# A change to a kernel

A Trainium2 kernel in Tile for eight cores. Each change is traced through the code before it is run; then its result is given, and at the end why.

## The inputs

From the reference program:

~~~python
kernel_name = 'mk_macaron_d1_jaxref_r4_f99b67'
~~~

The reference program's inputs, by name, type and shape, before any split over the cores:

~~~text
L0_attn_x: bfloat16 [4, 1024, 512]
L0_attn_Wq: bfloat16 [512, 512]
L0_attn_bq: bfloat16 [512]
L0_attn_Wk: bfloat16 [128, 512]
L0_attn_bk: bfloat16 [128]
L0_attn_Wv: bfloat16 [128, 512]
L0_attn_bv: bfloat16 [128]
L0_attn_Wo: bfloat16 [512, 512]
L0_attn_bo: bfloat16 [512]
L0_ffn_w_gate_up: bfloat16 [4096, 512]
L0_ffn_w_proj: bfloat16 [512, 2048]
~~~

## The kernel

This version passes the check below.

~~~python
import numpy as np
import ml_dtypes
import concourse.bass as bass
from concourse import mybir
from concourse.masks import make_identity
from concourse.kernels.custom_comms.mesh import (
    tile_mesh_allgather_device,
    tile_mesh_alltoall_device,
)
BF = mybir.dt.bfloat16
F32 = mybir.dt.float32
I32 = mybir.dt.int32
ACT = mybir.ActivationFunctionType
OP = mybir.AluOpType
AX = mybir.AxisListType
G8 = [list(range(8))]
CORES = ("core_a", "core_b", "hbm")
NB = 4
LN_EPS = 1e-5
RMS_EPS = 1.1920928955078125e-07
SQRT_MAGIC = float(0x1FBD1DF5)
EXP_SCALE = 0.25
SUM_MIN, SUM_MAX = 1e-32, 1e36
SHIFT = 4.0
M_BUFS = 3
def input_shard_spec():
    return {
        "L0_attn_x": (None, CORES, None),
        "L0_ffn_w_gate_up": (CORES, None),
        "L0_ffn_w_proj": (None, CORES),
    }
def _tables():
    pos = np.arange(1024, dtype=np.float64)[:, None]
    inv = 1.0 / 10000.0 ** (np.arange(0, 16, 2, dtype=np.float64) / 16)
    ang = pos * inv[None, :]
    c, s = np.cos(ang), np.sin(ang)
    rope = np.concatenate([c, c, -s, s], axis=1).astype(np.float32)
    k = np.arange(128)
    row = np.zeros(32)
    row[1:17], row[17:31] = 0.5, 0.125
    row[[8, 16]] = 1.0
    same = k[:, None] // 32 == k[None, :] // 32
    mask = (same * (k[None, :] % 32 == 0) * row[k % 32][:, None]).astype(ml_dtypes.bfloat16)
    keep = (k % 32 <= 16).astype(np.float32)[:, None]
    return rope, mask, keep
class Model:
    def __init__(self):
        self.pe = self.pool = self.act = self.dve = 0.0
        self.ready, self.used, self.slots = {}, {}, {}
        self.held = set()
    def hold(self, tile):
        self.held.add(tile[:].tensor.name)
    def drop(self, *tiles):
        for t in tiles:
            self.held.discard(t[:].tensor.name)
    def until(self, n):
        return 1e9 if n in self.held else self.used[n]
    def name(self, ap):
        return getattr(getattr(ap, "tensor", None), "name", None)
    def alloc(self, key, bufs, tile):
        n = tile[:].tensor.name
        slots = self.slots.setdefault(key, [])
        if len(slots) < bufs:
            slots.append(n)
            self.used[n] = 0.0
        else:
            old = min(slots, key=self.until)
            slots[slots.index(old)] = n
            self.used[n] = self.used[old]
        self.ready[n] = 0.0
    def free_at(self, key, bufs):
        slots = self.slots.get(key, [])
        return 0.0 if len(slots) < bufs else min(self.until(o) for o in slots)
    def at(self, out, ins):
        t = 0.0
        for a in ins:
            t = max(t, self.ready.get(self.name(a), 0.0))
        return max(t, self.used.get(self.name(out), 0.0) if self.ready.get(self.name(out)) == 0.0 else 0.0)
    def put(self, eng, dur, out, ins):
        t = self.at(out, ins)
        t = max(t, getattr(self, eng))
        setattr(self, eng, t + dur)
        self.done(t + dur, out, ins)
    def done(self, end, out, ins):
        for a in ins:
            n = self.name(a)
            if n in self.used:
                self.used[n] = max(self.used[n], end + 0.1)
        n = self.name(out)
        if n:
            self.ready[n] = max(self.ready.get(n, 0.0), end + 0.15)
            self.used[n] = max(self.used.get(n, 0.0), end + 0.1)
class Eng:
    def __init__(self, model, eng, real):
        self.model, self.eng, self.real = model, eng, real
    def cost(self, meth, out, ins):
        n = 1
        for d in out.shape[1:]:
            n *= d
        m = 1
        for a in ins:
            k = 1
            for d in a.shape[1:]:
                k *= d
            m = max(m, k)
        if self.eng == "pe":
            return 0.014 + n * 0.00049 if meth == "matmul" else 0.066
        if self.eng == "act":
            return 0.05 + n * 0.00084
        if self.eng == "pool":
            if n == 1:
                return 0.505
            return 0.08 + n * (0.0021 if meth == "tensor_tensor" else 0.0011)
        n = max(n, m)
        bf = all(a.dtype == BF for a in [out, *ins])
        sb = all(a.space != bass.MemoryType.PSUM for a in [out, *ins])
        per = 0.00104
        if bf and meth == "tensor_tensor" and sb:
            per /= 2
        elif bf and meth in ("tensor_copy", "tensor_scalar"):
            per /= 4 if sb else 2
        return 0.09 + n * per
    def __getattr__(self, meth):
        fn = getattr(self.real, meth)
        def call(*args, **kw):
            r = fn(*args, **kw)
            aps = [a for a in [*args, *kw.values()] if hasattr(a, "tensor") and hasattr(a, "shape")]
            out, ins = aps[0], [a for a in aps[1:]]
            self.model.put(self.eng, self.cost(meth, out, ins), out, ins)
            return r
        return call
class Pool:
    def __init__(self, model, real, name, bufs):
        self.model, self.real, self.name, self.bufs = model, real, name, bufs
    def tile(self, shape, dtype, name, tag=None, bufs=None):
        kw = {}
        if tag:
            kw["tag"] = tag
        if bufs:
            kw["bufs"] = bufs
        t = self.real.tile(shape, dtype, name=name, **kw)
        self.model.alloc((self.name, tag or name), bufs or self.bufs, t)
        return t
class NC:
    pass
def run_now(gen):
    while True:
        try:
            next(gen)
        except StopIteration as e:
            return e.value
class Kern:
    def __init__(self, tc, ins, outs):
        self.tc, self.ins, self.out = tc, ins, outs[0]
        self.model = m = Model()
        self.raw = tc.nc
        self.nc = nc = NC()
        nc.inline_tensor, nc.sync = tc.nc.inline_tensor, tc.nc.sync
        nc.tensor = Eng(m, "pe", tc.nc.tensor)
        nc.scalar = Eng(m, "act", tc.nc.scalar)
        nc.vector = Eng(m, "dve", tc.nc.vector)
        nc.gpsimd = Eng(m, "pool", tc.nc.gpsimd)
    def bank_key(self):
        m = self.model
        c = [(m.free_at(("pm", "M"), M_BUFS), "M")]
        if not (self.attending or self.prepared):
            c += [(m.free_at(("pp", t), 1), t) for t in ("S0", "S1")]
            c += [(m.free_at(("pa", "AV"), 1), "AV")]
        return min(c)
    def bank(self, shape, dtype, name):
        tag = self.bank_key()[1]
        pool = {"M": self.pm, "AV": self.pa}.get(tag, self.pp)
        t = pool.tile(shape, dtype, name=name, tag=tag)
        self.model.hold(t)
        return t
    def arrives(self, src, dst, dur, barrier=0.8):
        m = self.model
        t = m.at(dst[:], [src[:]])
        t = max(t, m.pool + barrier)
        m.pool = t + 0.1
        m.done(t + 0.1, src[:], [src[:]])
        m.ready[m.name(dst[:])] = t + dur + 1.9
    def setup(self):
        nc, tc, ins, sp = self.nc, self.tc, self.ins, self.sp
        rope_np, mask_np, keep_np = _tables()
        rope_d = nc.inline_tensor(rope_np, name="rope_tab")
        keep_d = nc.inline_tensor(keep_np, name="keep_tab")
        mask_d = nc.inline_tensor(mask_np, name="mask_tab")
        self.x0 = sp.tile([128, 512], BF, name="x0")
        self.x = sp.tile([128, NB - 1, 512], BF, name="x")
        self.idt = sp.tile([128, 128], BF, name="idt")
        make_identity(self.raw, self.idt[:])
        xin = ins["L0_attn_x"].rearrange("b p d -> p b d")
        gu = ins["L0_ffn_w_gate_up"].rearrange("(c p) d -> p c d", p=128)
        self.wnat = []
        for c in range(4):
            w = self.wk.tile([128, 512], BF, name="wnat", tag="wn", bufs=4)
            nc.sync.dma_start(out=w[:], in_=gu[:, c])
            self.wnat.append(w)
        self.pnat = self.wk.tile([128, 4, 256], BF, name="pnat", tag="p", bufs=5)
        self.raw.gpsimd.dma_start(out=self.x0[:], in_=ins["L0_attn_x"][0])
        self.raw.gpsimd.dma_start(
            out=self.pnat[:], in_=ins["L0_ffn_w_proj"].rearrange("(t p) h -> p t h", p=128)
        )
        nc.sync.dma_start(out=self.x[:], in_=xin[:, 1:4, :])
        self.mask = sp.tile([128, 128], BF, name="mask")
        self.rope = sp.tile([128, 32], F32, name="rope")
        self.bqkv = sp.tile([128, 768], BF, name="bqkv")
        self.bo = sp.tile([128, 512], BF, name="bo")
        self.anat = sp.tile([128, 10, 512], BF, name="anat", tag="big", bufs=2)
        nc.sync.dma_start(
            out=self.anat[:, 0:4, :], in_=ins["L0_attn_Wq"].rearrange("(t p) d -> p t d", p=128)
        )
        nc.sync.dma_start(out=self.anat[:, 4, :], in_=ins["L0_attn_Wk"][:, :])
        nc.sync.dma_start(out=self.anat[:, 5, :], in_=ins["L0_attn_Wv"][:, :])
        nc.sync.dma_start(out=self.bqkv[:, 0:512], in_=ins["L0_attn_bq"][:].partition_broadcast(128))
        nc.sync.dma_start(out=self.bqkv[:, 512:640], in_=ins["L0_attn_bk"][:].partition_broadcast(128))
        nc.sync.dma_start(out=self.bqkv[:, 640:768], in_=ins["L0_attn_bv"][:].partition_broadcast(128))
        nc.sync.dma_start(out=self.bo[:], in_=ins["L0_attn_bo"][:].partition_broadcast(128))
        pid = nc.sync.partition_id()
        nc.sync.dma_start(out=self.rope[:], in_=rope_d[bass.ds(pid * 128, 128), :])
        nc.sync.dma_start(out=self.mask[:], in_=mask_d[:, :])
        self.keep = sp.tile([128, 1], F32, name="keep")
        nc.sync.dma_start(out=self.keep[:], in_=keep_d[:, :])
        nc.sync.dma_start(
            out=self.anat[:, 6:10, :], in_=ins["L0_attn_Wo"].rearrange("(t p) d -> p t d", p=128)
        )
        self.ones = sp.tile([128, 1], BF, name="ones")
        nc.vector.memset(self.ones[:], 1.0)
        self.mhalf = sp.tile([128, 1], F32, name="mhalf")
        nc.vector.memset(self.mhalf[:], -0.5)
        self.send = []
    def send_buffer(self):
        nc = self.nc
        t = self.sp.tile([128, 8, 288], BF, name=f"send{len(self.send)}")
        nc.gpsimd.memset(t[:], 0.0)
        nc.gpsimd.memset(
            t[:, :, 128:256].rearrange("p r (i d) -> p r i d", d=32)[:, :, :, 0:1], 1.0
        )
        nc.gpsimd.memset(t[:, :, 256:257], 1.0)
        nc.gpsimd.memset(
            t[:, :, 0:128].rearrange("p r (i d) -> p r i d", d=32)[:, :, :, 0:1], SHIFT
        )
        self.send.append(t)
    def quant(self, n):
        nc, wk = self.nc, self.wk
        if n < 4:
            w, gs, pat = self.wnat[n][:], (8, 64), "p (g e) -> p g e"
            kw, kg = dict(e=64), None
        else:
            w, gs, pat = self.pnat[:, :, (n - 4) * 128 : (n - 3) * 128], (4, 2, 64), "p (t g e) -> p t g e"
            kw, kg = dict(e=64, g=2), dict(g=2)
        def big(t):
            return t.rearrange(pat, **kw)
        def small(t):
            return t[:].rearrange("p (t g) -> p t g", **kg) if kg else t[:]
        def bc(t):
            v = small(t)
            return v.unsqueeze(len(v.shape)).to_broadcast([128, *gs])
        wv = w.rearrange("p (g e) -> p g e", e=64) if n < 4 else w.rearrange("p t (g e) -> p t g e", e=64)
        pair = wk.tile([128, 2, 512], BF, name="q_aw", tag="p", bufs=5)
        aw, sg = pair[:, 0], pair[:, 1]
        nc.scalar.activation(big(aw), wv, ACT.Abs)
        nc.scalar.activation(big(sg), wv, ACT.Sign)
        ab = wk.tile([128, 8], F32, name="q_ab")
        nc.vector.tensor_reduce(small(ab), big(aw), AX.X, OP.add)
        s = wk.tile([128, 8], BF, name="q_s")
        nc.vector.tensor_scalar(s[:], ab[:], 1.0 / 64, 1e-8, OP.mult, OP.max)
        hs = wk.tile([128, 8], BF, name="q_hs")
        nc.vector.tensor_scalar(hs[:], s[:], 0.5, None, OP.mult)
        two = wk.tile([128, 2, 512], BF, name="q_two", tag="x2n", bufs=3)
        ss, mk = two[:, 0], two[:, 1]
        nc.gpsimd.tensor_tensor(big(ss), big(sg), bc(s), OP.mult)
        nc.vector.tensor_tensor(big(mk), big(aw), bc(hs), OP.is_gt)
        return mk, ss
    def g_weights(self):
        tc, nc = self.tc, self.nc
        q = {n: self.quant(n) for n in range(2)}
        self.wg = [self.sp.tile([128, 8, 512], BF, name=f"wg{c}") for c in range(4)]
        self.wp = [self.sp.tile([128, 8, 512], BF, name=f"wp{c}") for c in range(2)]
        dst = self.wg + self.wp
        with tc.collective(
            replica_groups=G8, shared_outs=[d[:] for d in dst], sems=6, stream="w"
        ) as cc:
            for n in range(6):
                qq = self.wk.tile([128, 512], BF, name="q_q", tag="xn", bufs=4)
                nc.vector.tensor_tensor(qq[:], q[n][0], q[n][1], OP.mult)
                if n + 2 < 6:
                    q[n + 2] = self.quant(n + 2)
                yield Y([qq], m=True)
                ps = self.bank([128, 4, 128], BF, name="tp")
                for k in range(4):
                    nc.tensor.transpose(ps[:, k, :], qq[:, k * 128 : (k + 1) * 128], self.idt[:])
                snd = self.wk.tile([128, 512], BF, name="w_snd", bufs=2)
                nc.scalar.copy(snd[:], ps[:].rearrange("p a b -> p (a b)"))
                self.model.drop(ps)
                yield Y([snd])
                cc.remote_dma_broadcast_einops(
                    dst[n][:], snd[:], remote_sem=cc.sems[n], repeat="R p f -> S p R f"
                )
                cc.wait_inc(cc.sems[n], 16, acquire=[dst[n][:]])
                self.arrives(snd, dst[n], 2.9, 0.0)
                arr = self.model.ready
                k0, k1 = dst[n][:].tensor.name, dst[n - 1][:].tensor.name
                if n:
                    arr[k0] = max(arr[k0], arr[k1] + 2.95)
        self.weights_done = True
        self.send_buffer()
    def g_attn_weights(self, lo, hi, at):
        nc, sp = self.nc, self.sp
        yield Y([], at=at)
        for t in range(lo, hi):
            ps = self.bank([128, 4, 128], BF, name="tp")
            for k in range(4):
                nc.tensor.transpose(
                    ps[:, k, :], self.anat[:, t, k * 128 : (k + 1) * 128], self.idt[:]
                )
            dst = (
                self.wqkv[:, :, t * 128 : (t + 1) * 128]
                if t < 6
                else self.wo[:, :, (t - 6) * 128 : (t - 5) * 128]
            )
            yield Y([ps])
            nc.scalar.copy(dst, ps[:])
            self.model.drop(ps)
            self.aw += 1
            yield Y([], m=True)
    def rsqrt(self, v, name):
        r = self.st.tile([128, 1], F32, name=name)
        self.nc.gpsimd.tensor_tensor(r[:], v, self.mhalf[:], OP.pow)
        return r[:]
    def ln(self, src):
        nc = self.nc
        st = self.st.tile([128, 6], F32, name="ln_st")
        nc.vector.bn_stats(st[:], src)
        mv = self.st.tile([128, 2], F32, name="ln_mv")
        nc.vector.bn_aggr(mv[:], st[:])
        ve = self.st.tile([128, 1], F32, name="ln_ve")
        nc.vector.tensor_scalar(ve[:], mv[:, 1:2], LN_EPS, None, OP.add)
        return mv, self.rsqrt(ve[:], "ln_r")
    def ln_apply(self, src, mv, r):
        nc = self.nc
        xn = self.wk.tile([128, 512], BF, name="xn", tag="xn", bufs=4)
        nc.vector.tensor_scalar(xn[:], src, mv[:, 0:1], r, OP.subtract, OP.mult)
        return xn
    def g_transT(self, xn, name):
        nc = self.nc
        yield Y([xn], m=True)
        ps = self.bank([128, 4, 128], BF, name="tp")
        for k in range(4):
            nc.tensor.transpose(ps[:, k, :], xn[:, k * 128 : (k + 1) * 128], self.idt[:])
        yield Y([ps])
        xt = self.wk.tile([128, 4, 128], BF, name=name, bufs=4)
        self.evacuate(xt[:], ps[:])
        self.model.drop(ps)
        return xt
    def warm(self, n):
        ps = self.bank([128, 512], F32, name="warm")
        for _ in range(n):
            self.nc.tensor.matmul(
                ps[:], lhsT=self.idt[:], rhs=self.wo[:, 0, :], start=True, stop=True
            )
        self.model.drop(ps)
    def evacuate(self, dst, src):
        if self.attending:
            self.nc.vector.tensor_copy(dst, src)
        else:
            self.nc.scalar.copy(dst, src)
    def g_chunk(self, xt, c, hf, res):
        nc = self.nc
        gu = self.bank([128, 2, 256], F32, name="gu")
        for half in range(2):
            for r in range(2):
                R = hf * 2 + r
                o = gu[:, half, r * 128 : (r + 1) * 128]
                for k in range(4):
                    nc.tensor.matmul(
                        o,
                        lhsT=self.wg[c][:, half * 4 + R, k * 128 : (k + 1) * 128],
                        rhs=xt[:, k, :],
                        start=k == 0,
                        stop=k == 3,
                    )
                if (half, r) != (1, 1):
                    yield Y([])
        self.spawn(self.g_gate(gu, c, hf, res))
    def g_gate(self, gu, c, hf, res):
        nc = self.nc
        yield Y([gu])
        th = self.wk.tile([128, 256], BF, name="th", bufs=4)
        silu = not self.started
        if silu:
            nc.scalar.activation(th[:], gu[:, 0, :], ACT.Silu)
        else:
            nc.scalar.activation(th[:], gu[:, 0, :], ACT.Tanh, scale=0.5)
        yield Y([th])
        h = self.wk.tile([128, 2, 128], BF, name="h", bufs=16)
        hv = h[:].rearrange("p a b -> p (a b)")
        if silu:
            nc.vector.scalar_tensor_tensor(hv, th[:], 2.0, gu[:, 1, :], OP.mult, OP.mult)
        else:
            a = self.wk.tile([128, 256], BF, name="a", bufs=3)
            nc.vector.scalar_tensor_tensor(a[:], th[:], 1.0, gu[:, 0, :], OP.add, OP.mult)
            nc.vector.tensor_tensor(hv, a[:], gu[:, 1, :], OP.mult)
        self.model.drop(gu)
        e = res[2 * c + hf] = [c, hf, h, None]
        yield Y([h])
        sq = self.wk.tile([128, 2, 128], BF, name="sq", bufs=16)
        nc.gpsimd.tensor_tensor(sq[:], h[:], h[:], OP.mult)
        e[3] = sq
    def spawn(self, gen):
        if self.fallback:
            run_now(gen)
        else:
            self.state.append([gen, next(gen), self.rank - 0.5])
            self.state.sort(key=lambda e: e[2])
    def g_ffn_up(self, src, res, warm=0):
        yield Y([], gate=lambda: self.ffns < 2)
        self.ffns += 1
        mv, r = self.ln(src)
        if warm:
            self.warm(warm)
        yield Y([r])
        xn = self.ln_apply(src, mv, r)
        xt = yield from self.g_transT(xn, "xnT")
        for c in range(4):
            for hf in range(2):
                yield Y([xt], m=True, gate=lambda: len(self.wg) > c and self.has(self.wg[c]))
                yield Y([xt, self.wg[c]], m=True)
                yield from self.g_chunk(xt, c, hf, res)
    def g_scale(self, res):
        nc = self.nc
        yield Y(lambda: [e[3] for e in res], m=True, gate=lambda: all(e and e[3] for e in res))
        ss = self.bank([128, 1], F32, name="ss")
        n = 0
        for c, hf, h, sq in res:
            for r in range(2):
                nc.tensor.matmul(
                    ss[:], lhsT=sq[:, r, :], rhs=self.ones[:], start=n == 0, stop=n == 15
                )
                n += 1
        yield Y([ss])
        v = self.st.tile([128, 1], F32, name="rms_v")
        nc.vector.tensor_scalar(v[:], ss[:], 4.0 / 2048, 16 * RMS_EPS, OP.mult, OP.add)
        self.model.drop(ss)
        yield Y([v])
        res.append(self.rsqrt(v[:], "rms_r"))
    def g_ffn_down(self, src, dst, res, parts=1, after=None):
        nc = self.nc
        yield Y([], gate=lambda: len(self.wp) > 1 and self.has(self.wp[1]))
        yield Y([*self.wp], m=True, gate=lambda: not self.y_busy and res[5])
        self.y_busy = True
        w = 512 // parts
        for part in range(parts):
            cols = slice(part * w, (part + 1) * w)
            y = self.bank([128, w], F32, name="y")
            for n in range(8):
                yield Y(lambda n=n: [res[n][2]], gate=lambda n=n: res[n])
                c, hf, h, sq = res[n]
                for r in range(2):
                    t = 4 * (hf * 2 + r) + c
                    nc.tensor.matmul(
                        y[:],
                        lhsT=h[:, r, :],
                        rhs=self.wp[t % 2][:, t // 2, cols],
                        start=n == 0 and r == 0,
                        stop=n == 7 and r == 1,
                    )
                    if r == 0:
                        yield Y([])
                if n == 5 and part == 0:
                    self.spawn(self.g_scale(res))
            yield Y(lambda: [y, res[8]], gate=lambda: len(res) > 8)
            nc.vector.scalar_tensor_tensor(dst[:, cols], y[:], res[8], src[:, cols], OP.mult, OP.add)
            self.model.drop(y)
            if after:
                yield from after(part, cols)
        self.ffns -= 1
        self.y_busy = False
    def g_qkv(self, b, x1):
        nc, tc = self.nc, self.tc
        yield Y([x1], gate=lambda: self.qkv_next == b)
        mv, r = self.ln(x1[:])
        yield Y([r])
        xn = self.ln_apply(x1[:], mv, r)
        xt = yield from self.g_transT(xn, "xnT")
        nc.gpsimd.tensor_tensor(self.x2[:, b, :], x1[:], self.bo[:], OP.add)
        yield Y([xt, self.wqkv], m=True, gate=lambda: self.aw >= 6)
        snd = self.send[0]
        qk = self.wk.tile([128, 40, 16], F32, name="qk", bufs=1)
        qkf = qk[:].rearrange("p h d -> p (h d)")
        pq = self.bank([128, 512], F32, name="qkv")
        for k in range(4):
            nc.tensor.matmul(
                pq[:], lhsT=xt[:, k, :], rhs=self.wqkv[:, k, 0:512], start=k == 0, stop=k == 3
            )
        yield Y([], m=True)
        pk = self.bank([128, 256], F32, name="qkv2")
        for k in range(4):
            nc.tensor.matmul(
                pk[:], lhsT=xt[:, k, :], rhs=self.wqkv[:, k, 512:768], start=k == 0, stop=k == 3
            )
        yield Y([pq])
        nc.vector.tensor_tensor(qkf[:, 0:512], pq[:], self.bqkv[:, 0:512], OP.add)
        yield Y([pk])
        nc.vector.tensor_tensor(qkf[:, 512:640], pk[:, 0:128], self.bqkv[:, 512:640], OP.add)
        t1 = self.wk.tile([128, 40, 16], F32, name="t1", bufs=1)
        t2 = self.wk.tile([128, 40, 16], F32, name="t2", bufs=1)
        rp = self.rope
        def bc(lo, hi):
            return rp[:, lo:hi].unsqueeze(1).to_broadcast([128, 40, hi - lo])
        nc.gpsimd.tensor_tensor(t1[:], qk[:], bc(0, 16), OP.mult)
        nc.vector.tensor_tensor(t2[:, :, 0:8], qk[:, :, 8:16], bc(16, 24), OP.mult)
        nc.vector.tensor_tensor(t2[:, :, 8:16], qk[:, :, 0:8], bc(24, 32), OP.mult)
        nc.vector.tensor_tensor(
            snd[:, :, 257:273],
            pk[:, 128:256].rearrange("p (h d) -> p h d", d=16),
            self.bqkv[:, 640:768].rearrange("p (h d) -> p h d", d=16),
            OP.add,
        )
        self.model.drop(pq, pk)
        yield Y([t1, t2])
        nc.vector.tensor_tensor(
            snd[:, :, 0:128].rearrange("p r (i d) -> p r i d", d=32)[:, :, :, 1:17],
            t1[:, 0:32, :].rearrange("p (r i) d -> p r i d", i=4),
            t2[:, 0:32, :].rearrange("p (r i) d -> p r i d", i=4),
            OP.add,
        )
        nc.vector.tensor_tensor(
            snd[:, :, 128:256].rearrange("p r (i d) -> p r i d", d=32)[:, :, :, 1:17],
            t1[:, 32:40, :].unsqueeze(2).to_broadcast([128, 8, 4, 16]),
            t2[:, 32:40, :].unsqueeze(2).to_broadcast([128, 8, 4, 16]),
            OP.add,
        )
        pair = snd[:, :, 0:256].rearrange("p r (i d) -> p r i d", d=32)
        lo, hi = pair[:, :, :, 1:8], pair[:, :, :, 9:16]
        nc.vector.tensor_tensor(pair[:, :, :, 17:24], lo, hi, OP.add)
        nc.vector.tensor_tensor(pair[:, :, :, 24:31], lo, hi, OP.subtract)
        yield Y([snd])
        rcv = self.sp.tile([128, 8, 288], BF, name="rcv", bufs=NB)
        tile_mesh_alltoall_device(
            tc, rcv[:], snd[:], "R p S f -> S p R f", replica_groups=G8, stream="a1"
        )
        self.arrives(snd, rcv, 1.64)
        self.rcv[b] = rcv
        self.qkv_next = b + 1
        yield Y([rcv], m=True, gate=lambda: self.att_done >= b - 1 and self.prep_next == b)
    def g_heads(self, b):
        nc = self.nc
        rcv = self.rcv[b]
        yield Y([rcv], m=True)
        pk = self.bank([128, 8, 128], BF, name="tp")
        for R in range(8):
            nc.tensor.transpose(pk[:, R, :], rcv[:, R, 128:256], self.idt[:])
        yield Y([pk])
        kT = self.sp.tile([128, 1024], BF, name="kT", bufs=2)
        self.evacuate(kT[:], pk[:].rearrange("p a b -> p (a b)"))
        self.model.drop(pk)
        yield Y([], m=True)
        pq = self.bank([128, 8, 128], BF, name="tp")
        for R in range(8):
            nc.tensor.transpose(pq[:, R, :], rcv[:, R, 0:128], self.idt[:])
        yield Y([pq])
        qr = self.wk.tile([128, 1024], BF, name="qr", bufs=1)
        self.evacuate(qr[:], pq[:].rearrange("p a b -> p (a b)"))
        self.model.drop(pq)
        vv = self.sp.tile([128, 8, 32], BF, name="vv", bufs=2)
        nc.gpsimd.tensor_copy(vv[:], rcv[:, :, 256:288])
        return kT, qr, vv
    def g_prep(self, b):
        nc = self.nc
        kT, qr, vv = yield from self.g_heads(b)
        yield Y([kT])
        hi = self.st.tile([128, 1], F32, name="k_hi")
        lo = self.st.tile([128, 1], F32, name="k_lo")
        df = self.st.tile([128, 1], F32, name="k_df")
        nc.vector.tensor_reduce(hi[:], kT[:], AX.X, OP.max)
        yield Y([hi])
        nc.vector.tensor_reduce(lo[:], kT[:], AX.X, OP.min)
        yield Y([lo, qr])
        nc.vector.tensor_tensor(df[:], hi[:], lo[:], OP.subtract)
        t = self.wk.tile([128, 1024], BF, name="e_u", bufs=1)
        nc.vector.tensor_scalar(t[:], qr[:], 0.0, df[:], OP.max, OP.mult)
        yield Y([t])
        nc.vector.scalar_tensor_tensor(t[:], qr[:], lo[:], t[:], OP.mult, OP.add)
        yield Y([t])
        s2 = self.wk.tile([128, 1024], BF, name="e_s", bufs=1)
        if self.attending:
            nc.vector.tensor_tensor(s2[:], t[:], t[:], OP.mult)
        else:
            nc.scalar.activation(s2[:], t[:], ACT.Square)
        self.prepared = self.prepared or b == 0
        self.started = True
        qT = self.sp.tile([128, 1024], BF, name="qT", bufs=2)
        for j in range(2):
            sl = slice(j * 512, (j + 1) * 512)
            yield Y([s2], m=True)
            pe = self.bank([128, 512], F32, name="est")
            nc.tensor.matmul(pe[:], lhsT=self.mask[:], rhs=s2[:, sl], start=True, stop=True)
            yield Y([pe])
            y = self.wk.tile([128, 512], I32, name="e_y")
            nc.vector.tensor_scalar(y[:], pe[:].bitcast(I32), 0.5, SQRT_MAGIC, OP.mult, OP.add)
            self.model.drop(pe)
            nc.vector.scalar_tensor_tensor(
                qT[:, sl], qr[:, sl], self.keep[:], y[:].bitcast(F32), OP.mult, OP.subtract
            )
        self.kqv[b] = (kT, qT, vv)
        self.prep_next = b + 1
    def scores(self, b, qc, kt, pair=None):
        nc, m = self.nc, self.model
        kT, qT, vv = self.kqv[b]
        prs = range(2) if pair is None else [pair]
        ps = {pr: self.pp.tile([128, 2, 512], F32, name="s", tag=f"S{pr}") for pr in prs}
        for pr in prs:
            for i in (2 * pr, 2 * pr + 1):
                self.raw.tensor.matmul(
                    ps[pr][:, i % 2, :],
                    lhsT=kT[32 * i : 32 * i + 32, kt * 128 : (kt + 1) * 128],
                    rhs=qT[32 * i : 32 * i + 32, qc * 512 : (qc + 1) * 512],
                    start=True,
                    stop=True,
                )
        m.put("pe", 0.42, ps[prs[0]][:], [kT[:], qT[:], ps[prs[-1]][:]])
        m.done(m.pe, ps[prs[-1]][:], [])
        p = []
        for pr in prs:
            t = self.wk.tile([128, 2, 512], BF, name="p", bufs=5)
            nc.scalar.activation(t[:], ps[pr][:], ACT.Exp, scale=EXP_SCALE)
            p.append(t)
        return p
    def pv(self, b, kt, p, av):
        vv = self.kqv[b][2]
        for pr in range(2):
            for i in (2 * pr, 2 * pr + 1):
                self.raw.tensor.matmul(
                    av[32 * i : 32 * i + 32, :],
                    lhsT=vv[:, kt, :],
                    rhs=p[pr][:, i % 2, :],
                    start=kt == 0,
                    stop=kt == 7,
                )
        self.model.put("pe", 0.37, av[:], [vv[:], p[0][:], p[1][:]])
    def o_copy(self, av):
        o = self.wk.tile([128, 512], BF, name="o", tag="wn", bufs=4)
        self.nc.vector.tensor_copy(o[:], av[:])
        return o
    def g_out(self, b, qc, o):
        nc, tc = self.nc, self.tc
        yield Y([o], m=True)
        if qc == 0:
            self.snd2 = self.sp.tile([128, 8, 64], BF, name="snd2", bufs=2)
        pt = self.bank([128, 4, 128], BF, name="tpo")
        for j in range(4):
            nc.tensor.transpose(pt[:, j, :], o[:, j * 128 : (j + 1) * 128], self.idt[:])
        yield Y([pt])
        pv = pt[:].rearrange("p j (i d) -> p j i d", d=32)
        n = 2 * b + qc
        nc.vector.tensor_copy(
            self.dens[:, n * 16 : n * 16 + 16].rearrange("p (j i) -> p j i", i=4).unsqueeze(3),
            pv[:, :, :, 0:1],
        )
        rc = self.st.tile([128, 4, 4, 1], F32, name="rc")
        nc.vector.tensor_scalar(rc[:], pv[:, :, :, 0:1], SUM_MIN, None, OP.max)
        nc.vector.reciprocal(rc[:], rc[:])
        nc.vector.tensor_tensor(
            self.snd2[:, qc * 4 : qc * 4 + 4, :].rearrange("p j (i d) -> p j i d", d=16),
            pv[:, :, :, 1:17],
            rc[:].to_broadcast([128, 4, 4, 16]),
            OP.mult,
        )
        self.model.drop(pt)
        if qc == 1:
            yield Y([self.snd2])
            rcv2 = self.sp.tile([128, 8, 64], BF, name="rcv2", bufs=NB)
            tile_mesh_alltoall_device(
                tc, rcv2[:], self.snd2[:], "R p S f -> S p R f", replica_groups=G8, stream="a2"
            )
            self.rcv2[b] = rcv2
            self.arrives(self.snd2, rcv2, 0.4)
    def g_check(self):
        nc, tc, st = self.nc, self.tc, self.st
        n = self.dens.shape[1]
        g1 = st.tile([128, n], BF, name="c_lo", bufs=1)
        nc.vector.tensor_scalar(g1[:], self.dens[:], SUM_MIN, None, OP.is_ge)
        g2 = st.tile([128, n], BF, name="c_hi", bufs=1)
        nc.vector.scalar_tensor_tensor(g2[:], self.dens[:], SUM_MAX, g1[:], OP.is_le, OP.mult)
        mine = st.tile([128, 32], BF, name="c_mine", bufs=1)
        g = st.tile([128, 1], BF, name="c_g", bufs=1)
        nc.vector.tensor_reduce(g[:], g2[:], AX.X, OP.min)
        nc.vector.tensor_copy(mine[:], g[:].to_broadcast([128, 32]))
        yield Y([mine])
        every = st.tile([128, 8, 32], BF, name="c_every", bufs=1)
        tile_mesh_allgather_device(
            tc, every[:], mine[:], "R p f -> S p R f", replica_groups=G8, stream="c"
        )
        self.arrives(mine, every, 0.2)
        yield Y([every])
        ok = st.tile([128, 1], BF, name="c_ok", bufs=1)
        nc.vector.tensor_reduce(ok[:], every[:].rearrange("p r f -> p (r f)"), AX.X, OP.min)
        yield Y([ok], m=True)
        ps = self.bank([128, 1], F32, name="count")
        nc.tensor.matmul(ps[0:1, :], lhsT=ok[:], rhs=self.ones[:], start=True, stop=True)
        self.unsafe = st.tile([1, 1], I32, name="unsafe", bufs=1)
        self.model.drop(ps)
        nc.vector.tensor_scalar(self.unsafe[:], ps[0:1, :], -1.0, 128.0, OP.mult, OP.add)
    def exact_batch(self, b):
        nc = self.nc
        self.attending = self.fallback = True
        kT, qr, vv = run_now(self.g_heads(b))
        mx = self.st.tile([128, 32], F32, name="mx", bufs=1)
        for j in range(8):
            for i in range(4):
                ps = self.pp.tile([128, 2, 512], F32, name="full", tag=f"S{i % 2}")
                for h in range(2):
                    nc.tensor.matmul(
                        ps[:, h, :],
                        lhsT=qr[32 * i : 32 * i + 17, j * 128 : (j + 1) * 128],
                        rhs=kT[32 * i : 32 * i + 17, h * 512 : (h + 1) * 512],
                        start=True,
                        stop=True,
                    )
                nc.vector.tensor_reduce(mx[:, j * 4 + i : j * 4 + i + 1], ps[:], AX.XY, OP.max)
        nm = self.wk.tile([128, 8, 4, 32], BF, name="nm", tag="e_u", bufs=1)
        nc.vector.memset(nm[:], 0.0)
        nc.vector.tensor_scalar(
            nm[:, :, :, 0:1],
            mx[:].rearrange("p (j i) -> p j i", i=4).unsqueeze(3),
            -1.0,
            SHIFT,
            OP.mult,
            OP.add,
        )
        pt = self.bank([128, 8, 128], BF, name="tp")
        self.model.drop(pt)
        for j in range(8):
            nc.tensor.transpose(pt[:, j, :], nm[:, j].rearrange("p i d -> p (i d)"), self.idt[:])
        qT = self.sp.tile([128, 1024], BF, name="qT", bufs=2)
        nc.vector.scalar_tensor_tensor(
            qT[:], qr[:], self.keep[:], pt[:].rearrange("p a b -> p (a b)"), OP.mult, OP.add
        )
        self.kqv[b] = (kT, qT, vv)
        for qc in range(2):
            av = self.pa.tile([128, 512], F32, name="av", tag="AV")
            for kt in range(8):
                self.pv(b, kt, self.scores(b, qc, kt), av)
            run_now(self.g_out(b, qc, self.o_copy(av)))
        run_now(self.g_tail(b))
    def g_tail(self, b):
        nc, tc = self.nc, self.tc
        yield Y([self.rcv2[b]], gate=lambda: self.ffns < 2)
        at = yield from self.g_transT(self.rcv2[b][:].rearrange("p a b -> p (a b)"), "xnT")
        yield Y([at, self.wo], m=True, gate=lambda: self.aw >= 10)
        ps = self.bank([128, 512], F32, name="wo")
        for k in range(4):
            nc.tensor.matmul(
                ps[:], lhsT=at[:, k, :], rhs=self.wo[:, k, :], start=k == 0, stop=k == 3
            )
        yield Y([ps])
        x2n = self.wk.tile([128, 512], F32, name="x2n", tag="x2n", bufs=3)
        x2 = x2n[:]
        nc.vector.tensor_tensor(x2, ps[:], self.x2[:, b, :], OP.add)
        self.model.drop(ps)
        res = [None] * 8
        yield from self.g_ffn_up(x2, res, 8 if b == NB - 1 else 0)
        self.finishing = self.finishing or b == NB - 1
        x3 = self.wk.tile([128, 512], BF, name="x3", tag="wn", bufs=4)
        parts = 2 if b == NB - 1 else 1
        allx = self.sp.tile([128, parts, 8, 512 // parts], BF, name="allx", tag="big", bufs=2)
        def store(part, cols):
            yield Y([x3])
            dst = allx[:, part]
            tile_mesh_allgather_device(
                tc, dst, x3[:, cols], "R p f -> S p R f", replica_groups=G8, stream="o"
            )
            self.arrives(x3, allx, 2.9 / parts)
            out = self.out[b].rearrange("(r p) d -> p r d", p=128)
            nc.sync.dma_start(out=out[:, :, cols], in_=dst)
        yield from self.g_ffn_down(x2, x3[:], res, parts, store)
    def g_front(self, b):
        res = [None] * 8
        x = self.x[:, b - 1, :] if b else self.x0[:]
        yield Y([], at=5.0 + 4.0 * b)
        yield from self.g_ffn_up(x, res)
        x1 = self.wk.tile([128, 512], F32, name="x1", bufs=3)
        yield from self.g_ffn_down(x, x1[:], res)
        yield from self.g_qkv(b, x1)
        yield from self.g_prep(b)
    def g_attention(self):
        prev = None
        for b in range(NB):
            yield Y([], gate=lambda: b in self.kqv and self.scores_free())
            kT, qT, vv = self.kqv[b]
            yield Y([kT, qT, vv])
            self.attending = True
            for qc in range(2):
                av = None
                for kt in range(8):
                    if self.split and prev:
                        p = self.scores(b, qc, kt, 0)
                        pb, pqc, pkt, pp_, pav = prev
                        yield Y(pp_)
                        p += self.scores(b, qc, kt, 1)
                        self.pv(pb, pkt, pp_, pav)
                    else:
                        p = self.scores(b, qc, kt)
                        if prev:
                            pb, pqc, pkt, pp_, pav = prev
                            self.pv(pb, pkt, pp_, pav)
                    if prev and pkt == 7:
                        self.spawn(self.g_out(pb, pqc, self.o_copy(pav)))
                        if pqc == 1:
                            self.att_done = pb + 1
                    if av is None:
                        av = self.pa.tile([128, 512], F32, name="av", tag="AV")
                    prev = (b, qc, kt, p, av)
                    yield Y(p, early=p[:1])
        pb, pqc, pkt, pp_, pav = prev
        self.pv(pb, pkt, pp_, pav)
        o = self.o_copy(pav)
        self.attending = self.prepared = False
        yield from self.g_out(pb, pqc, o)
        self.att_done = NB
    def scores_free(self):
        m = self.model
        return self.attending or all(
            m.free_at(k, 1) < 1e8 for k in (("pp", "S0"), ("pp", "S1"), ("pa", "AV"))
        )
    def has(self, t):
        return self.model.ready[t[:].tensor.name] > 0.0
    def run(self):
        tc, nc = self.tc, self.nc
        with (
            tc.sbuf_pool(name="sp", bufs=1) as sp,
            tc.sbuf_pool(name="wk", bufs=2) as wk,
            tc.sbuf_pool(name="st", bufs=6) as st,
            tc.psum_pool(name="pp", bufs=1) as pp,
            tc.psum_pool(name="pa", bufs=1) as pa,
            tc.psum_pool(name="pm", bufs=M_BUFS) as pm,
        ):
            m = self.model
            self.sp, self.wk, self.st = Pool(m, sp, "sp", 1), Pool(m, wk, "wk", 2), Pool(m, st, "st", 6)
            self.pp, self.pa, self.pm = Pool(m, pp, "pp", 1), Pool(m, pa, "pa", 1), Pool(m, pm, "pm", M_BUFS)
            self.setup()
            self.x2 = self.sp.tile([128, NB, 512], F32, name="x2")
            self.wqkv = self.sp.tile([128, 4, 768], BF, name="wqkv")
            self.wo = self.sp.tile([128, 4, 512], BF, name="wo")
            self.dens = self.sp.tile([128, 16 * 2 * NB], BF, name="dens")
            self.rcv, self.kqv, self.rcv2 = {}, {}, {}
            self.schedule()
            unsafe = self.raw.values_load(self.unsafe[0:1, 0:1], min_val=0, max_val=128)
            with tc.If(unsafe > 0):
                for b in range(NB):
                    self.exact_batch(b)
    def schedule(self):
        m = self.model
        self.wg, self.wp, self.aw = [], [], 0
        self.attending = self.split = self.prepared = False
        self.ffns, self.y_busy, self.att_done = 0, False, 0
        m.pool = 2.5
        for n, w in enumerate([*self.wnat, self.x0, self.pnat, self.x]):
            m.ready[w[:].tensor.name] = 2.3 + 0.72 * n
        m.act = 1.4
        self.weights_done = False
        streams = [self.g_weights(), self.g_attention()]
        streams += [self.g_front(0), self.g_attn_weights(0, 6, 16.0)]
        streams += [self.g_front(b) for b in range(1, NB)]
        streams += [self.g_attn_weights(6, 10, 40.0)]
        streams += [self.g_tail(b) for b in (3, 0, 1, 2)]
        self.finishing = self.fallback = False
        self.qkv_next = self.prep_next = 0
        self.started = False
        state = self.state = [[g, Y([]), n] for n, g in enumerate(streams)]
        for n, b in enumerate((3, 0, 1, 2)):
            state[n - 4][1] = Y([], gate=lambda b=b: b in self.rcv2)
        ready = Y([], gate=lambda: self.att_done == NB and self.finishing)
        state.append([self.g_check(), ready, len(state)])
        def at(y):
            needs = y.needs() if callable(y.needs) else y.needs
            t = max([y.at, *(m.ready[m.name(t if isinstance(t, bass.AP) else t[:])] for t in needs)])
            return max(t, self.bank_key()[0]) if y.m else t
        E = mybir.EngineType
        with self.tc.manual_schedule(engines={E.PE, E.Pool, E.DVE, E.Activation}):
            while state:
                self.place(state, at)
    def place(self, state, at):
        m = self.model
        times = [(at(e[1]), e) for e in state if e[1].gate is None or e[1].gate()]
        assert times
        e = next((e for t, e in times if t <= m.pe + 0.1), None)
        self.split = False
        if e is None:
            t, e = min(times, key=lambda te: te[0])
            for o in state:
                if o[1].early and at(Y(o[1].early)) < t - 0.3:
                    e, self.split = o, True
        self.rank = e[2]
        try:
            e[1] = next(e[0])
        except StopIteration:
            state.remove(e)
class Y:
    def __init__(self, needs, m=False, at=0.0, gate=None, early=None):
        self.needs, self.m, self.at, self.gate, self.early = needs, m, at, gate, early
def kernel(tc, ins, outs):
    Kern(tc, ins, outs).run()
~~~

## The check

Each version is built for the chip and then run in the instruction-level simulator with its race detector on. The run must end, and the outputs must be finite and agree with the reference within bounds. A version can fail by a data race, a semaphore race, a deadlock, NaN or inf, wrong values, a read of memory that it has not written, or a refusal by the build. The simulator fills memory that was never written with NaN and refuses most reads of bytes that still belong to an earlier tile. Tile gives a tile its slot at its first write; tiles of one tag take their slots in the order in which the code first writes them, while other ready work may be reordered; a deadlock over slots is found when the kernel is built.

## Change 1, to the kernel above

~~~diff
--- before.py
+++ after.py
@@ -22,6 +22,8 @@
 EXP_SCALE = 0.25
 SUM_MIN, SUM_MAX = 1e-32, 1e36
 SHIFT = 4.0
+PV_GROUP = 2
+PV_BUFS = 7
 M_BUFS = 3
 def input_shard_spec():
     return {
@@ -606,12 +608,11 @@
             )
         self.kqv[b] = (kT, qT, vv)
         self.prep_next = b + 1
-    def scores(self, b, qc, kt, pair=None):
+    def scores(self, b, qc, kt):
         nc, m = self.nc, self.model
         kT, qT, vv = self.kqv[b]
-        prs = range(2) if pair is None else [pair]
-        ps = {pr: self.pp.tile([128, 2, 512], F32, name="s", tag=f"S{pr}") for pr in prs}
-        for pr in prs:
+        ps = {pr: self.pp.tile([128, 2, 512], F32, name="s", tag=f"S{pr}") for pr in range(2)}
+        for pr in range(2):
             for i in (2 * pr, 2 * pr + 1):
                 self.raw.tensor.matmul(
                     ps[pr][:, i % 2, :],
@@ -620,11 +621,11 @@
                     start=True,
                     stop=True,
                 )
-        m.put("pe", 0.42, ps[prs[0]][:], [kT[:], qT[:], ps[prs[-1]][:]])
-        m.done(m.pe, ps[prs[-1]][:], [])
+        m.put("pe", 0.42, ps[0][:], [kT[:], qT[:], ps[1][:]])
+        m.done(m.pe, ps[1][:], [])
         p = []
-        for pr in prs:
-            t = self.wk.tile([128, 2, 512], BF, name="p", bufs=5)
+        for pr in range(2):
+            t = self.wk.tile([128, 2, 512], BF, name="p", bufs=PV_BUFS)
             nc.scalar.activation(t[:], ps[pr][:], ACT.Exp, scale=EXP_SCALE)
             p.append(t)
         return p
@@ -786,7 +787,7 @@
         yield from self.g_qkv(b, x1)
         yield from self.g_prep(b)
     def g_attention(self):
-        prev = None
+        todo = []
         for b in range(NB):
             yield Y([], gate=lambda: b in self.kqv and self.scores_free())
             kT, qT, vv = self.kqv[b]
@@ -795,31 +796,30 @@
             for qc in range(2):
                 av = None
                 for kt in range(8):
-                    if self.split and prev:
-                        p = self.scores(b, qc, kt, 0)
-                        pb, pqc, pkt, pp_, pav = prev
-                        yield Y(pp_)
-                        p += self.scores(b, qc, kt, 1)
-                        self.pv(pb, pkt, pp_, pav)
-                    else:
-                        p = self.scores(b, qc, kt)
-                        if prev:
-                            pb, pqc, pkt, pp_, pav = prev
-                            self.pv(pb, pkt, pp_, pav)
-                    if prev and pkt == 7:
-                        self.spawn(self.g_out(pb, pqc, self.o_copy(pav)))
-                        if pqc == 1:
-                            self.att_done = pb + 1
+                    p = self.scores(b, qc, kt)
+                    self.steps += 1
+                    last = b == NB - 1 and qc == 1 and kt > 4
+                    if todo and ((todo[-1][2] + 1) % PV_GROUP == 0 or last):
+                        self.pv_all(todo)
                     if av is None:
                         av = self.pa.tile([128, 512], F32, name="av", tag="AV")
-                    prev = (b, qc, kt, p, av)
-                    yield Y(p, early=p[:1])
-        pb, pqc, pkt, pp_, pav = prev
-        self.pv(pb, pkt, pp_, pav)
-        o = self.o_copy(pav)
+                    todo.append((b, qc, kt, p, av))
+                    yield Y(p)
         self.attending = self.prepared = False
-        yield from self.g_out(pb, pqc, o)
+        yield from self.pv_all(todo, now=True)
         self.att_done = NB
+    def pv_all(self, todo, now=False):
+        for b, qc, kt, p, av in todo:
+            self.pv(b, kt, p, av)
+        b, qc, kt, p, av = todo[-1]
+        todo.clear()
+        if kt == 7:
+            out = self.g_out(b, qc, self.o_copy(av))
+            if now:
+                return out
+            self.spawn(out)
+            if qc == 1:
+                self.att_done = b + 1
     def scores_free(self):
         m = self.model
         return self.attending or all(
@@ -854,7 +854,7 @@
     def schedule(self):
         m = self.model
         self.wg, self.wp, self.aw = [], [], 0
-        self.attending = self.split = self.prepared = False
+        self.attending = self.prepared = False
         self.ffns, self.y_busy, self.att_done = 0, False, 0
         m.pool = 2.5
         for n, w in enumerate([*self.wnat, self.x0, self.pnat, self.x]):
@@ -869,6 +869,7 @@
         self.finishing = self.fallback = False
         self.qkv_next = self.prep_next = 0
         self.started = False
+        self.steps = 0
         state = self.state = [[g, Y([]), n] for n, g in enumerate(streams)]
         for n, b in enumerate((3, 0, 1, 2)):
             state[n - 4][1] = Y([], gate=lambda b=b: b in self.rcv2)
@@ -887,19 +888,15 @@
         times = [(at(e[1]), e) for e in state if e[1].gate is None or e[1].gate()]
         assert times
         e = next((e for t, e in times if t <= m.pe + 0.1), None)
-        self.split = False
         if e is None:
             t, e = min(times, key=lambda te: te[0])
-            for o in state:
-                if o[1].early and at(Y(o[1].early)) < t - 0.3:
-                    e, self.split = o, True
         self.rank = e[2]
         try:
             e[1] = next(e[0])
         except StopIteration:
             state.remove(e)
 class Y:
-    def __init__(self, needs, m=False, at=0.0, gate=None, early=None):
-        self.needs, self.m, self.at, self.gate, self.early = needs, m, at, gate, early
+    def __init__(self, needs, m=False, at=0.0, gate=None):
+        self.needs, self.m, self.at, self.gate = needs, m, at, gate
 def kernel(tc, ins, outs):
     Kern(tc, ins, outs).run()
~~~

### Trace

**Step 1. The hunks, in order.**
- Constants: `PV_GROUP = 2` and `PV_BUFS = 7` are added.
- `scores`: the `pair` argument goes. Both pairs are always written, into tags `S0` and `S1` of `pp`.
- `scores`: the model calls name `ps[0]` and `ps[1]`. The exp tile becomes `self.wk.tile([128, 2, 512], BF, name="p", bufs=PV_BUFS)`, so pool `wk`, name `p`, goes from 5 to 7 buffers.
- `g_attention`: `prev` becomes a list `todo`, PV runs in groups, and the split path goes.
- `pv_all`: new. It issues the pending PVs, clears the list and copies `av` out at `kt == 7`.
- `schedule`, `place`, `Y`: `split` and `early` are removed and `self.steps = 0` is added.

**Step 2. Names.** `self.steps += 1` needs an earlier value. `self.steps = 0` is set in `schedule` before the `while state` loop starts any generator. The only printed caller passing `pair` was the removed branch; `exact_batch` calls `self.scores(b, qc, kt)`. The only `early=` user was `yield Y(p, early=p[:1])`, now `yield Y(p)`. No dangling name remains.

**Step 3. The PV loop by hand.** For b=0, qc=0:
- kt=0: scores, `todo` empty, `av` made, append 0.
- kt=1: `todo[-1][2]` is 0 and 1 % 2 is 1, so no flush; append 1.
- kt=2: scores first, then 2 % 2 == 0 flushes kt 0 and 1; append 2.
- Middle trip kt=4: flushes 2 and 3.
- qc=1, kt=0: the last entry is 7 and 8 % 2 == 0, so kt 6 and 7 of the old `av` are flushed before the new `av` is taken.

Could a group mix two `av` tiles? Pairs are (0,1), (2,3), (4,5), (6,7), so each lies inside one qc.

**Step 4. The tail.** For b=3, qc=1:
- kt=4 flushes 2 and 3 and appends 4.
- kt=5 has `last` true and flushes 4.
- kt=6 flushes 5.
- kt=7 flushes 6 and appends 7.

After the loop, `pv_all(todo, now=True)` issues kt=7, copies `av` and returns the `g_out` generator, which `yield from` accepts. Every kt is multiplied once, with `start=kt == 0` first and `stop=kt == 7` last. The values come out the same.

**Step 5. PSUM.** `pp` has S0 and S1 at 4 KiB each, four banks. `pa` has one bank and `pm` three, which makes eight. Nothing here grew. The four PVs of one kt write `av[32 * i : 32 * i + 32, :]`, four separate quadrants of one bank. The Trainium skill's PSUM page makes the zero region bank × quadrant, so one `start` does not clear a neighbour's bits.

**Step 6. Deadlock over `p` slots?** At kt=2, p tiles of kt 0, 1 and 2 are live before the flush: 6 tiles. Seven slots hold them. The seventh and eighth come at kt=3, after the PVs of 0 and 1 were issued; those free four slots. The PE order is scores of kt=2, then PV of 0 and 1, and these PVs need only exps of kt 0 and 1, which come earlier on ACT. No cycle appears with 7.

**Step 7. Gates.** `att_done = b + 1` is still set when the kt=7 group of qc=1 flushes, at the first step of the next batch, as before. Batch 1 becomes ready with `att_done >= 0`, batch 2 needs 1, which batch 1's first step sets. The chain advances.

**Step 8. Tag `p` elsewhere.** `pnat` has `tag="p", bufs=5` and `q_aw` has `tag="p", bufs=5`; both lines are unchanged. The exp tile shares that tag through its name, now with 7. The kernel thus asks for two buffer counts under one tag. How the builder resolves this is not printed. With the larger count taken, tag `p` needs 7 × 2048 = 14336 bytes, up from 10240.

**Step 9. Does the extra 4096 bytes fit?** Bytes per partition, padded to 32.
- `sp`: x0 1024, x 3072, idt 256, big 2 × 10240 = 20480, mask 256, rope 128, bqkv 1536, bo 1024, keep, ones and mhalf 96, send0 4608. Running total 32480.
- `sp` continued: wg 32768, wp 16384, rcv 4 × 4608 = 18432, kT 4096, vv 1024, qT 4096, snd2 2048, rcv2 4096, x2 8192, wqkv 6144, wo 4096, dens 256. Total `sp` 134112.
- `wk` without `p`: wn 4096, q_ab, q_s and q_hs 192, x2n 6144, xn 4096, w_snd 2048, xnT 4096, th 2048, h 8192, a 1536, sq 8192, qk, t1 and t2 7680, qr 2048, e_u 2048, e_s 2048, e_y 4096, x1 6144. That is 64704.
- `st`: nine small tags × 6 × 32 = 1728, rc 384, c_lo and c_hi 512, c_mine 64, c_g 32, c_every 512, c_ok 32, unsafe 32, mx 128. Total 3424.

With 5 buffers: 134112 + 64704 + 10240 + 3424 = 212480. With 7: 216576.

**Step 10. The limit.** The Trainium skill's SBUF page gives 224 KiB active per partition less 16 KiB of DMA-descriptor scratch: about 212,800 bytes. The version before fits with about 350 bytes spare. With 7 buffers it exceeds the limit by about 3,750 bytes. All three SBUF pools are opened in one `with` and stay open together, so no space is reused between them. No hunk shrinks another SBUF tile.

**Step 11. What could undo this.** Were the first request under the tag, `pnat` with 5, to fix the count, space would be unchanged. Six exp tiles would then meet 5 slots, and the slot for the sixth would come only from a PV written later in the code. The printed lines do not show such a rule. A builder that compares the counts would refuse as well.

**Step 12. Weighing.** The arithmetic of the attention loop, the banks and the gates hold. The fault met first is at allocation: tag `p` at 7 buffers adds 4096 bytes to a budget with about 350 left, and its other users still declare 5. The forecast is a refusal by the build for lack of SBUF or for the conflicting count.

Verdict before the run: the build refuses it (chance of passing: 14 in 100).

### Result

The version was refused by the build.

~~~text
AssertionError: In a pool, same tags must have the same bufs, align_bytes and offset, but bufs 7 != 5 or align_bytes 32 != 32 or offset None != None for p
~~~

## Trying a fix

Step 8 found it: the exp tile's `PV_BUFS` is the message's 7, and `pnat` and `q_aw` hold the 5 under `p`. Matching them at 7 exposes step 10's overrun of about 3,750 bytes, so single slots for `e_y`, `a` and `w_snd` must return 2048 + 1024 + 1024 bytes.

~~~diff
--- before.py
+++ after.py
@@ -200,5 +200,5 @@
             nc.sync.dma_start(out=w[:], in_=gu[:, c])
             self.wnat.append(w)
-        self.pnat = self.wk.tile([128, 4, 256], BF, name="pnat", tag="p", bufs=5)
+        self.pnat = self.wk.tile([128, 4, 256], BF, name="pnat", tag="p", bufs=PV_BUFS)
         self.raw.gpsimd.dma_start(out=self.x0[:], in_=ins["L0_attn_x"][0])
         self.raw.gpsimd.dma_start(
@@ -261,5 +261,5 @@
             return v.unsqueeze(len(v.shape)).to_broadcast([128, *gs])
         wv = w.rearrange("p (g e) -> p g e", e=64) if n < 4 else w.rearrange("p t (g e) -> p t g e", e=64)
-        pair = wk.tile([128, 2, 512], BF, name="q_aw", tag="p", bufs=5)
+        pair = wk.tile([128, 2, 512], BF, name="q_aw", tag="p", bufs=PV_BUFS)
         aw, sg = pair[:, 0], pair[:, 1]
         nc.scalar.activation(big(aw), wv, ACT.Abs)
@@ -294,5 +294,5 @@
                 for k in range(4):
                     nc.tensor.transpose(ps[:, k, :], qq[:, k * 128 : (k + 1) * 128], self.idt[:])
-                snd = self.wk.tile([128, 512], BF, name="w_snd", bufs=2)
+                snd = self.wk.tile([128, 512], BF, name="w_snd", bufs=1)
                 nc.scalar.copy(snd[:], ps[:].rearrange("p a b -> p (a b)"))
                 self.model.drop(ps)
@@ -402,5 +402,5 @@
             nc.vector.scalar_tensor_tensor(hv, th[:], 2.0, gu[:, 1, :], OP.mult, OP.mult)
         else:
-            a = self.wk.tile([128, 256], BF, name="a", bufs=3)
+            a = self.wk.tile([128, 256], BF, name="a", bufs=1)
             nc.vector.scalar_tensor_tensor(a[:], th[:], 1.0, gu[:, 0, :], OP.add, OP.mult)
             nc.vector.tensor_tensor(hv, a[:], gu[:, 1, :], OP.mult)
@@ -601,5 +601,5 @@
             nc.tensor.matmul(pe[:], lhsT=self.mask[:], rhs=s2[:, sl], start=True, stop=True)
             yield Y([pe])
-            y = self.wk.tile([128, 512], I32, name="e_y")
+            y = self.wk.tile([128, 512], I32, name="e_y", bufs=1)
             nc.vector.tensor_scalar(y[:], pe[:].bitcast(I32), 0.5, SQRT_MAGIC, OP.mult, OP.add)
             self.model.drop(pe)
~~~

All users of `p` now request 7, and the 4096 added bytes are returned, leaving the total at 212480. `e_y` and `a` are written and consumed by adjacent DVE instructions. Each `w_snd` broadcast is issued before the next copy is written, so its single slot can free. The remaining risk is a different placement order from the timing model, or a fault in grouped PV that the refusal hid; a pass is likely. Chance of passing: 82 in 100.

The patched version passed the check.

The run confirms that equal counts of 7 build and that the whole patched version passes, though not on a chip. The patch cures the fault for the check and keeps the grouped PV. It gives up the second buffer of `e_y` and `w_snd` and two of three of `a`. "must return" is too strong: other tiles could give the bytes, and no run tested the overrun or a single hunk alone.

## Why change 1 failed

The builder requires every request for one tag in a pool to give the same `bufs`, `align_bytes` and `offset`; the rule comes from the message, in which only the `bufs` differ. Here a tile without a tag is counted under its name, and the `Pool.tile` wrapper hands `bufs` straight to the real pool. The kernel before the change wrote one count in all three places, which protected it.

On a chip. The build refuses this version, so no program exists and nothing reaches a chip.

The trace in hindsight. The forecast was right. Step 8 decided it by finding two counts under one tag, but called the builder's answer "not printed"; step 11 named a comparison of counts only as a possibility. Step 12 is half right: "The fault met first is at allocation: tag `p` at 7 buffers adds 4096 bytes" puts the space first, while the refusal reported is the unequal count, which the same sentence names second. The sums of steps 9 and 10 recount correctly to 212480 and 216576 bytes, the second about 3,750 over the limit; no run tested that overflow. The patched version does not have it, since its three single slots bring the total back to 212480. The result settles the doubt of step 11 whether the first request fixes the count: unequal counts are refused.

To carry over. When a change alters `bufs`, `align_bytes`, `offset` or the tag of a tile, list every tile of that pool with the same tag, counting a tile without a tag under its name where its offset is None as here, and check that all ask for the same values before adding up the space.
